# A change to a kernel

A Trainium2 kernel in raw Bass. Each change is traced through the code before it is run; then its result is given, and at the end why.

## The inputs

From the reference program:

~~~python
kernel_name = 'mk_flamingo_gated_d2_seqx_r4_70f2af'
~~~

The reference program's inputs, by name, type and shape:

~~~text
x: float32 [4, 512, 256]
ctx_1024: float32 [4, 64, 256]
mask_1x1xSxS2_ik0: int32 [1, 1, 512, 64]
g_xattn: float32 [2]
g_ffn: float32 [2]
L0_xattn_Wq: float32 [256, 256]
L0_xattn_Wk: float32 [256, 256]
L0_xattn_Wv: float32 [256, 256]
L0_xattn_Wo: float32 [256, 256]
L0_ffn_Wr: float32 [256, 8]
L0_ffn_br: float32 [8]
L0_ffn_W1: float32 [8, 256, 1024]
L0_ffn_b1: float32 [8, 1024]
L0_ffn_W2: float32 [8, 1024, 512]
L0_ffn_b2: float32 [8, 512]
L0_ffn_W3: float32 [8, 512, 256]
L0_ffn_b3: float32 [8, 256]
L1_xattn_Wq_w: float32 [256, 256]
L1_xattn_Wq_b: float32 [256]
L1_xattn_Wk_w: float32 [256, 256]
L1_xattn_Wk_b: float32 [256]
L1_xattn_Wv_w: float32 [256, 256]
L1_xattn_Wv_b: float32 [256]
L1_xattn_Wo_w: float32 [256, 256]
L1_xattn_Wo_b: float32 [256]
L1_ffn_gate_w: float32 [2, 256]
L1_ffn_w1: float32 [2, 256, 1024]
L1_ffn_b1: float32 [2, 1024]
L1_ffn_w2: float32 [2, 1024, 256]
L1_ffn_b2: float32 [2, 256]
L1_ffn_sw1: float32 [256, 1024]
L1_ffn_sb1: float32 [1024]
L1_ffn_sw2: float32 [1024, 256]
L1_ffn_sb2: float32 [256]
~~~

## The kernel

This version passes the check below. Parts that the changes do not touch are left out, as marked.

~~~python
import numpy as np
from contextlib import ExitStack
import concourse.bass as bass
from concourse import mybir
F32 = mybir.dt.float32
F32R = mybir.dt.float32r
BF16 = mybir.dt.bfloat16
I32 = mybir.dt.int32
ALU = mybir.AluOpType
ACT = mybir.ActivationFunctionType
AX = mybir.AxisListType
B, S, D = 4, 512, 256
# ... lines 13 to 15 left out
P = 128
T = B * S
NT = T // P
# ... lines 19 to 22 left out
E0, F1, F2 = 8, 1024, 512
E1, FH = 2, 1024
M1, M2, MH = F1 // P, F2 // P, FH // P
SLOT = 256
HALVES = SLOT // P
SLOTS0 = T // SLOT + E0 - 1
# ... lines 29 to 34 left out
BITS = 4
HIDDEN_BANKS = (2, 3, 6, 7)
# ... lines 37 to 44 left out
def normalise(nc, pool, mv, half, tmp, rstd, shift, step, count):
    def link(ins):
# ... lines 47 to 49 left out
        pool.wait_ge(step, count)
    link(nc.gpsimd.tensor_scalar(half, mv[:, :, 1], EPS, -0.5, ALU.add, ALU.mult))
    for _ in range(3):
# ... lines 53 to 58 left out
def normalise_on_vector(nc, dve, mv, var, tmp, rstd, shift, step, q):
    count = 7 * q
    def link(ins):
# ... lines 62 to 64 left out
        dve.wait_ge(step, count)
# ... lines 66 to 89 left out
def sigmoid_attention(nc, k, io):
# ... lines 91 to 93 left out
    LAST = len(NORMS) - 1
# ... lines 95 to 97 left out
    with ctx:
        def sb(name, shape, dt=F32):
            return ctx.enter_context(nc.sbuf_tensor(f"a_{name}", shape, dt))
# ... lines 101 to 122 left out
        warm = sb("warm", [P, 1])
# ... lines 124 to 129 left out
        wh_ok, wl_ok, kp_done, kT_ok, odd_ok, kzh_ok, kzl_ok = (
            sem(n) for n in ("wh_ok", "wl_ok", "kp_done", "kT_ok", "odd_ok", "kzh_ok", "kzl_ok"))
# ... lines 132 to 150 left out
        ps = k["ps"]
        block = ctx.enter_context(nc.Block(no_gpsimd_drain=True))
        @block.sync
        def _(sp):
# ... lines 155 to 179 left out
        def _(pool):
# ... lines 181 to 222 left out
            for q in range(1, LAST):
# ... lines 224 to 232 left out
                else:
# ... lines 234 to 237 left out
                    if b == 1:
# ... lines 239 to 242 left out
                        pool.dma_start(ex, k["xs0"][bass.ds(e * T, SLOT), :].rearrange("(t p) d -> p t d", p=P)).then_inc(ex_ld, 16)
# ... lines 244 to 246 left out
            pool.sem_inc(early.rows_out, 1)
            scatter(B - 2)
        @block.scalar
        def _(act):
            def input_hi(b):
                act.wait_ge(t1_done, b + 1)
                nc.scalar.activation(k["xT_hi"][:, b % 2], ps[:, 0:2, :], ACT.Copy).then_inc(th1_ok, 1)
            def q_hi(b):
# ... lines 255 to 257 left out
                nc.scalar.activation(qT_hi[:, b % 2], ps[:, 2:4, :], ACT.Copy).then_inc(qh_ok, 1)
# ... lines 259 to 265 left out
            def output_hi(b, c):
# ... lines 267 to 269 left out
                nc.scalar.activation(oT_hi[:, c], ps[:, 6 + c, :], ACT.Copy).then_inc(oh_ok, 1)
            act.wait_ge(i_ok, 5)
            flat = kz_hi[:].rearrange("p c b r a n -> p (c b r a n)").rearrange("p (a n) -> p a n", n=P)
            nc.scalar.activation(flat, k["ident"][:, None, :].to_broadcast([P, KZ // P, P]), ACT.Copy, scale=0.0).then_inc(kz0, 1)
            act.wait_ge(k["ctx_ld"], 16)
            nc.scalar.activation(ctx_hi[:], ctx_raw[:, :, :, None, :].to_broadcast([P, C, B, 2, KEYS]), ACT.Copy).then_inc(ctxh_ok, 1)
            act.wait_ge(wk_ld, 16)
            def weights_hi(w):
                nc.scalar.activation(w_hi[:, w], w_raw[:, w], ACT.Copy).then_inc(wh_ok, 1)
# ... lines 279 to 295 left out
            nc.scalar.activation(kT[:].rearrange("p c b n -> p c (b n)"), ps[:, 4:6, 0:B * KEYS], ACT.Copy).then_inc(kT_ok, 1)
            act.wait_ge(odd_ok, 1)
            act.wait_ge(kT_ok, 1)
            act.wait_ge(kz0, KZ_FILLS)
            def spread(j):
                for a in range(2):
                    r = slice(2 * HD * j, 2 * HD * (j + 1))
                    nc.scalar.activation(kz_hi[r, :, :, j, a, :].rearrange("p c b n -> p (c b) n"),
                                         kT[r].rearrange("p c b n -> p (c b) n"), ACT.Copy, scale=odd[r, a:a + 1]).then_inc(kzh_ok, 1)
# ... lines 305 to 309 left out
            for s in range(B + 1):
# ... lines 311 to 327 left out
                if s >= 1:
# ... lines 329 to 331 left out
                    nc.scalar.activation(xrT[:], ps[:, 0:2, :], ACT.Copy).then_inc(th2_ok, 1)
                if s < B:
                    output_hi(s, 1)
                if s == B - 1:
                    act.wait_ge(et_done, 1)
                    nc.scalar.activation(early.rows, ps[:, 5, :].rearrange("p (c n) -> p c n", c=C), ACT.Copy).then_inc(et_ok, 1)
# ... lines 338 to 342 left out
        def _(dve):
# ... lines 344 to 400 left out
            def place(b, bank):
# ... lines 402 to 462 left out
            for s in range(B + 1):
# ... lines 464 to 471 left out
                if s >= 2:
                    place(s - 2, 4 if s == B else 0)
# ... lines 474 to 486 left out
        def _(pe):
# ... lines 488 to 600 left out
            pe.wait_ge(kT_ok, 1)
# ... lines 602 to 639 left out
class EarlySlot:
# ... lines 641 to 643 left out
    def __init__(self, nc, k, sb):
# ... lines 645 to 648 left out
        self.nc, self.ps = nc, k["ps"]
        self.w1, self.w2, self.w3 = sb("w1_raw", [P, M1, C, P]), sb("w2_raw", [P, M2, M1, P]), sb("w3_raw", [P, M2, D])
        self.star, self.be = sb("star", [1, 1], I32), sb("star_be", [P, M1 + M2])
# ... lines 652 to 654 left out
        self.rows, self.h2 = k["xn"][:, HALVES:HALVES + C], k["xn"][:, TB:TB + M2]
        self.w1_ld, self.w2_ld, self.w3_ld, self.b_ld = (sem(n) for n in ("ew1_ld", "ew2_ld", "ew3_ld", "eb_ld"))
        self.done, self.gelu_ok, self.y_done, self.y_st = (sem(n) for n in ("eh_done", "eg_ok", "ey_done", "ey_st"))
        self.rows_out = sem("rows_out")
    def load(self, sp, io):
        e = sp.value_load(self.star[0:1, 0:1], min_val=0, max_val=E0 - 1)
        sp.dma_start(self.w1[:], io["W1"][bass.ds(e * P, P)]).then_inc(self.w1_ld, 16)
        sp.dma_start(self.be[:], io["b12"][:, bass.ds(e * (M1 + M2), M1 + M2)]).then_inc(self.b_ld, 16)
        sp.dma_start(self.w2[:], io["W2"][bass.ds(e * P, P)]).then_inc(self.w2_ld, 16)
        sp.dma_start(self.w3[:], io["W3"][bass.ds(e * P, P)]).then_inc(self.w3_ld, 16)
# ... lines 665 to 686 left out
    def third_layer(self, pe, parts):
        pe.wait_ge(self.w3_ld, 16)
        for j in parts:
            pe.wait_ge(self.gelu_ok, M1 + j + 1)
            for t in range(HALVES):
                last = self.nc.tensor.matmul(self.result(t), self.h2[:, j, t * P:(t + 1) * P], self.w3[:, j],
                                             start=j == 0, stop=j == M2 - 1)
                if j == M2 - 1:
                    last.then_inc(self.y_done, 1)
    def gelu(self, act, chunks):
        for m in chunks:
# ... lines 698 to 702 left out
            self.nc.scalar.activation(self.hidden(m), self.bank(m), ACT.Gelu, bias=self.be[:, m:m + 1]).then_inc(self.gelu_ok, 1)
class Head:
    AHEAD = 2
    NORMS = 2 * B
    def __init__(self, nc, k, sb, stack):
        def sem(name):
            return stack.enter_context(nc.semaphore(f"h_{name}"))
# ... lines 710 to 721 left out
    def gather(self, pool, b):
        for t in range(b * TB, (b + 1) * TB):
            pool.indirect_dma_start(out=self.k["xn"][:, t, :], out_offset=None, in_=self.k["ys0"],
                                    in_offset=bass.IndirectOffsetOnAxis(ap=self.k["back0"][:, t:t + 1], axis=0)).then_inc(self.yg_ok[b], 16)
# ... lines 726 to 741 left out
    def norm_chain(self, dve, q):
# ... lines 743 to 746 left out
        nc.vector.tensor_scalar(self.rstd[:, q].bitcast(I32), self.var[:].bitcast(I32), -0.5, float(RSQRT_SEED),
# ... lines 748 to 757 left out
def softmax_attention(nc, k, io):
# ... lines 759 to 768 left out
    with ctx:
        def sb(name, shape, dt=F32):
            return ctx.enter_context(nc.sbuf_tensor(f"s_{name}", shape, dt))
        def sem(name):
            return ctx.enter_context(nc.semaphore(f"s_{name}"))
# ... lines 774 to 782 left out
        mask_i, cap = sb("mask_i", [P, TB, KEYS], I32), sb("cap", [P, TB, KEYS])
# ... lines 784 to 803 left out
        ps = k["ps"]
# ... lines 805 to 809 left out
        def _(sp):
# ... lines 811 to 818 left out
                sp.dma_start(f32(sw1_lo(h)), k["fw"][0, E1, :, h * FH:(h + 1) * FH]).then_inc(f1_ld[h], 16)
            sp.wait_ge(s_done, NT // 2)
            for h in range(2):
                sp.dma_start(f32(sw2_lo(h)), k["fw"][1, E1, :, h * FH:(h + 1) * FH]).then_inc(f2_ld[h], 16)
        @block.gpsimd
        def _(pool):
            nc.gpsimd.memset(bo[:], 0.0).then_inc(bo0, 1)
# ... lines 826 to 832 stand in the diff
            pool.wait_ge(yg_ok[2], 16 * TB)
            head.gather(pool, 3)
            for n in range(NT + 1):
                if n < NT:
                    pool.wait_ge(mx_ok, n + 1)
                    nc.gpsimd.tensor_tensor(sc[:, n % 3], sc[:, n % 3], top[:, n % 2, :, None].to_broadcast([P, HEADS, KEYS]),
# ... lines 839 to 852 left out
        def _(act):
# ... lines 854 to 864 left out
            def transposed_hi(b, done, ok):
                act.wait_ge(done, b + 1)
                nc.scalar.activation(k["xT_hi"][:, :, b * S:(b + 1) * S], ps[:, 0:2, :], ACT.Copy).then_inc(ok, 1)
# ... lines 868 to 882 left out
            def weights_hi(w):
                nc.scalar.activation(w_hi[:, w], w_raw[:, 2 + w], ACT.Copy).then_inc(wh_ok, 1)
# ... lines 885 to 891 left out
            for h in range(2):
                act.wait_ge(f1_ld[h], 16)
                nc.scalar.activation(sw1_hi(h), f32(sw1_lo(h)), ACT.Copy).then_inc(f1h_ok, 1)
            for n in range(TICKS):
# ... lines 896 to 901 left out
                if r == 3 and 0 <= b - 1 < B:
# ... lines 903 to 905 left out
                    nc.scalar.activation(oT_hi[:], ps[:, 2:4, :], ACT.Copy).then_inc(oh_ok, 1)
                if n in ROWS_AT:
                    transposed_hi(ROWS_AT[n], t2_done, th2_ok)
                if 2 <= n < NT + 2:
# ... lines 910 to 913 left out
                    nc.scalar.activation(pT[:, :, i * P:(i + 1) * P], ps[:, 4:6, :].rearrange("p a (j q) -> p (a j) q", q=P),
                                         ACT.Copy).then_inc(pc_ok, 1)
# ... lines 916 to 921 left out
                if n == NT:
                    act.wait_ge(s_done, NT)
                    for h in range(2):
                        act.wait_ge(f2_ld[h], 16)
                        nc.scalar.activation(sw2_hi(h), f32(sw2_lo(h)), ACT.Copy).then_inc(f2h_ok, 1)
# ... lines 927 to 929 left out
        def _(dve):
# ... lines 931 to 1044 left out
        def _(pe):
# ... lines 1046 to 1198 left out
def routing_steps(nc, k, L, sb, sem):
    E = E1 if L else E0
    lg, pos, meta, xs = (k[f"{n}{L}"] for n in ("lg", "pos", "meta", "xs"))
# ... lines 1202 to 1206 left out
    if L:
        spare = k["lg0"][:].rearrange("p t e -> p (t e)").rearrange("p (n e t) -> p n e t", e=E, t=NT)
        tot, inside, upto = (spare[:, i] for i in range(3))
        place = spare[:, 3].rearrange("p e t -> p (e t)").rearrange("p (t e) -> p t e", e=E)
    else:
        tot, inside, upto = (sb(n, [P, E, NT])[:] for n in ("tot", "inside", "upto"))
        place = sb("place", [P, NT, E])[:]
# ... lines 1214 to 1220 left out
    word = sb("word", [P, E])
    posf = top
    chain_s, consts, oh_ok, pre_ok, pos_ok, scat, meta_ok = (
        sem(n) for n in ("r_chain", "consts", "oh_ok", "pre_ok", "pos_ok", "scat", "meta_ok"))
    if L:
        exp_step = sem("exp_step")
    ps = k["ps"]
    def on_pool(pool, meanwhile):
        for e in range(E):
            nc.gpsimd.memset(rank[:, e:e + 1], float(E - e)).then_inc(consts, 1)
        for j in range(T // SLOT):
            nc.gpsimd.memset(step[:, j:j + 1], float(j * SLOT)).then_inc(consts, 1)
        nc.gpsimd.memset(ones[:], 1.0).then_inc(consts, 1)
        nc.gpsimd.memset(ends[:, 0:1], 0.0).then_inc(consts, 1)
        nc.gpsimd.memset(seen[:, 0:1], 0.0).then_inc(consts, 1)
        nc.gpsimd.memset(meta[:], 0).then_inc(consts, 1)
        nc.gpsimd.memset(inside, 1.0).then_inc(consts, 1)
        pool.wait_ge(consts, E + T // SLOT + 5)
        nc.gpsimd.memset(inside[:, :, 0:1], 0.0).then_inc(consts, 1)
        meanwhile()
        pool.wait_ge(pos_ok, 1)
        for t in range(NT):
            pool.indirect_dma_start(out=xs, out_offset=bass.IndirectOffsetOnAxis(ap=pos[:, t:t + 1], axis=0),
# ... lines 1244 to 1249 left out
    def on_dve(dve, between=lambda step: None):
# ... lines 1251 to 1261 left out
        dve.wait_ge(consts, E + T // SLOT + 6)
# ... lines 1263 to 1280 left out
        link(nc.vector.scalar_tensor_tensor(out=word[:], in0=ends[:, 1:E + 1], scalar=float(1 << BITS), in1=ends[:, 0:E],
                                            op0=ALU.mult, op1=ALU.add))
        link(nc.vector.scalar_tensor_tensor(out=word[:], in0=seen[:, 0:E], scalar=float(1 << 2 * BITS), in1=word[:],
                                            op0=ALU.mult, op1=ALU.add))
        nc.vector.tensor_copy(meta[0:1, 0:E], word[0:1, :]).then_inc(meta_ok, 1)
# ... lines 1286 to 1290 left out
        link(nc.vector.tensor_tensor(place, ps[:, 0, 0:NT * E].rearrange("p (t e) -> p t e", e=E),
                                     tot.rearrange("p e t -> p t e"), ALU.add))
        link(nc.vector.tensor_tensor(place, place, oh[:], ALU.mult))
        link(nc.vector.tensor_reduce(posf[:], place, AX.X, ALU.add))
# ... lines 1295 to 1301 left out
def slots_of(nc, eng, meta, e, most):
    word = eng.value_load(meta[0:1, bass.ds(e, 1)], min_val=0, max_val=(((E0 << BITS) + most) << BITS) + most)
    why = "the table is built with these bounds"
    n0 = nc.s_assert_within(eng.snap(word & ((1 << BITS) - 1)), 0, most - 1, skip_runtime_bounds_check_because=why)
    n1 = nc.s_assert_within(eng.snap((word >> BITS) & ((1 << BITS) - 1)), 0, most, skip_runtime_bounds_check_because=why)
    v = nc.s_assert_within(eng.snap(word >> 2 * BITS), 0, E0, skip_runtime_bounds_check_because=why)
    return n0, n1, v
def experts_phase(nc, k, io):
    BL = M1 + M2
    UNIT_BITS = (E0 * T // P).bit_length() - 1
    ctx = ExitStack()
    with ctx:
        def sb(name, shape, dt=F32):
            return ctx.enter_context(nc.sbuf_tensor(f"e_{name}", shape, dt))
# ... lines 1316 to 1322 left out
        w3_hi, w3_lo = (sb(n, [P, M2, D], F32R) for n in ("w3_hi", "w3_lo"))
        w2_hi, w2_lo = (k[n][:].rearrange("p b c n -> p (b c n)").rearrange("p (m j n) -> p m j n", m=M2, j=M1) for n in ("kz_hi", "kz_lo"))
# ... lines 1325 to 1330 left out
        RING = len(HIDDEN_BANKS)
# ... lines 1332 to 1334 left out
        warm = sb("warm", [P, 2])
        be, be_next = sb("be", [P, BL]), sb("be_next", [P, BL])
# ... lines 1337 to 1339 left out
        h32 = sb("h32", [P, RING, SLOT])
        h_hi, h_lo = sb("h_hi", [P, BL, SLOT], F32R), sb("h_lo", [P, BL, SLOT], F32R)
        yo = k["xn"][:, 0:HALVES]
        b_ld, w1_ld, w3_ld, xg_ld = (sem(n) for n in ("b_ld", "w1_ld", "w3_ld", "xg_ld"))
        y_st = k["y0_st"]
# ... lines 1345 to 1347 left out
        ps, meta, xs, ys = k["ps"], k["meta0"], k["xs0"], k["ys0"]
        LAST, UNITS, BLOCKS = B - 1, T // SLOT, T // P
# ... lines 1350 to 1352 left out
        step, over = sb("r_step", [P, BLOCKS]), sb("r_over", [P, E0, BLOCKS])
        slots, some, ends, seen, ones, word = (sb(n, [P, w]) for n, w in (
            ("r_slots", E0), ("r_some", E0), ("r_ends", E0 + 1), ("r_prior", E0 + 1), ("r_ones", E0), ("r_word", E0)))
        spare, count = sb("r_spare", [P, E0]), sb("r_count", [P, SLOTS0 + 1])
        past, rowf = sb("r_past", [P, SLOTS0 + 1, E0]), sb("r_rowf", [P, SLOTS0 + 1])
        rows = sb("r_rows", [1, SLOTS0 + 1], I32)
        skip, visit, visit_ok = sb("r_skip", [P, SLOTS0 + 1, E0]), sb("r_visit", [1, SLOTS0 + 1], I32), sem("visit_ok")
        rest, full, origin = sb("r_rest", [P, E0]), sb("r_full", [P, E0]), sb("r_start", [P, 2])
        counted, early_at, early_ok = sb("r_counted", [P, SLOTS0 + 1]), sb("r_early", [1, 1], I32), sem("early_ok")
        bounds, posy = sb("r_bounds", [P, E0]), sb("r_posy", [P, NT])
# ... lines 1363 to 1373 stand in the diff
        xu = sb("xu", [P, D])
        yu, hu, w1u = sb("yu", [P, D]), sb("hu", [P, BL, P]), sb("w1u", [P, M1, C, P])
        b3u, one = sb("b3u", [1, D]), sb("one", [1, P])
        u1_ld, u2_ld, u3_ld, ux_ld, ub3_ld = sem("u1_ld"), [sem(f"u2_ld{a}") for a in range(2)], sem("u3_ld"), sem("ux_ld"), sem("ub3_ld")
        ub1_ld, ub2_ld = sem("ub1_ld"), sem("ub2_ld")
        ut_done, ug_ok, uhb_done, ugelu_ok, uy_done, uy_used = (
            sem(n) for n in ("ut_done", "ug_ok", "uhb_done", "ugelu_ok", "uy_done", "uy_used"))
# ... lines 1381 to 1387 left out
        kb_ld, kp_done, vp_done, kT_ok, kTh_ok, kTl_ok = (sem(n) for n in ("kb_ld", "kp_done", "vp_done", "kT_ok", "kTh_ok", "kTl_ok"))
# ... lines 1389 to 1394 left out
        yu_st = k["yu_st"]
        UNIT_BANK = 1
        WORDS = (2 * SLOTS0 + 2 << UNIT_BITS) - 1
        def unit_word(eng, u):
            word = eng.value_load(words[0:1, bass.ds(u, 1)], min_val=0, max_val=WORDS)
            why = "the table is built with these bounds"
            block = nc.s_assert_within(eng.snap(word & ((1 << UNIT_BITS) - 1)), 0, E0 * BLOCKS - 1, skip_runtime_bounds_check_because=why)
            place = nc.s_assert_within(eng.snap(word >> UNIT_BITS), 0, 2 * SLOTS0 + 1, skip_runtime_bounds_check_because=why)
            return block, place
        def unit_expert(eng, u):
            return eng.value_load(whose[0:1, bass.ds(u, 1)], min_val=0, max_val=E0 - 1)
        def unit_count(eng):
            return eng.value_load(meta[0:1, E0 + 2:E0 + 3], min_val=1, max_val=E0)
        block = ctx.enter_context(nc.Block(no_gpsimd_drain=True))
        @block.sync
        def _(sp):
            sp.wait_ge(meta_ok, 4)
            sp.wait_ge(early.done, M1)
            with sp.Fori(0, E0) as e:
                n0, n1, v = slots_of(nc, sp, meta, e, SLOTS0)
                with sp.If(n0 < n1):
                    sp.wait_ge(w1l_ok, v * W1Q + 1)
                    sp.dma_start(w1_raw[:], io["W1"][bass.ds(e * P, P)]).then_inc(w1_ld, 16)
                    sp.wait_ge(be_ok, v + 1)
                    sp.dma_start(be_next[:], io["b12"][:, bass.ds(e * BL, BL)]).then_inc(b_ld, 16)
                    sp.wait_ge(xg_ld, 16)
                    sp.wait_ge(early.done, BL)
                    for h in range(2):
                        sp.wait_ge(w2l_ok, v * M2 + (h + 1) * M2 // 2)
                        cols = slice(h * M2 // 2, (h + 1) * M2 // 2)
                        sp.dma_start(w2_raw[:, cols], io["W2"][bass.ds(e * P, P), cols]).then_inc(w2_ld[h], 16)
                    sp.wait_ge(w3l_ok, v + 1)
                    sp.wait_ge(early.y_done, HALVES)
                    sp.dma_start(w3_raw[:], io["W3"][bass.ds(e * P, P)]).then_inc(w3_ld, 16)
                sp.end_ifs()
            visits = sp.value_load(meta[0:1, E0:E0 + 1], min_val=1, max_val=E0)
            sp.wait_ge(be_ok, visits + 1)
            sp.dma_start(be_next[:, 0:M1], io["b12"][:, 0:M1]).then_inc(w1_ld, 16)
            sp.dma_start(be_next[:, M1:BL], io["b12"][:, M1:BL]).then_inc(b_ld, 16)
            for which in range(2):
                for f in range(E1 + 1):
                    if which and f == 0:
                        sp.wait_ge(w2l_ok, visits * M2 + M2)
# ... lines 1438 to 1443 left out
            sp.wait_ge(rows_ok, 4)
            block, _ = unit_word(sp, 0)
            sp.dma_start(xu[:], xs[bass.ds(block * P, P), :]).then_inc(ux_ld, 16)
            units = unit_count(sp)
            with sp.Fori(0, units) as u:
                e = unit_expert(sp, u)
                ahead, _ = unit_word(sp, u + 1)
                sp.wait_ge(uhb_done, u * BL + M1)
# ... lines 1452 to 1457 stand in the diff
                    sp.dma_start(w2_raw[:, cols], io["W2"][bass.ds(e * P, P), cols]).then_inc(u2_ld[a], 16)
# ... lines 1459 to 1467 stand in the diff
            def bucket_of(s):
                block = pool.value_load(rows[0:1, bass.ds(s, 1)], min_val=0, max_val=E0 * UNITS)
                return xs[bass.ds(block * SLOT, SLOT), :].rearrange("(t p) d -> p t d", p=P)
            def result_in_front_of(s):
                place = pool.value_load(result_at[0:1, bass.ds(s, 1)], min_val=0, max_val=2 * SLOTS0 + 1)
                return ys[bass.ds(place * P, SLOT), :].rearrange("(t p) d -> p t d", p=P)
            def slot(s, e=None):
# ... lines 1475 to 1477 left out
                if e is not None:
                    pool.dma_start(b3e[:], io["b3"][:, bass.ds(e * D, D)]).then_inc(b3_ld, 16)
                pool.dma_start(result_in_front_of(s), yo).then_inc(y_st, 16)
            for j in range(BLOCKS):
                nc.gpsimd.memset(step[:, j:j + 1], float(j * P)).then_inc(consts, 1)
            nc.gpsimd.memset(ones[:], 1.0).then_inc(consts, 1)
            nc.gpsimd.memset(ends[:, 0:1], 0.0).then_inc(consts, 1)
            nc.gpsimd.memset(seen[:, 0:1], 0.0).then_inc(consts, 1)
            nc.gpsimd.memset(first[:, 0:1], 0.0).then_inc(consts, 1)
# ... lines 1487 to 1492 stand in the diff
            for j in range(SLOTS0 + 1):
                nc.gpsimd.memset(count[:, j:j + 1], float(j)).then_inc(consts, 1)
            pool.wait_ge(r_pos_ok, 1)
            for t in range(LAST * TB, NT):
                pool.indirect_dma_start(out=xs, out_offset=bass.IndirectOffsetOnAxis(ap=k["pos0"][:, t:t + 1], axis=0),
                                        in_=k["xn"][:, t, :], in_offset=None).then_inc(k["scat0"], 16)
            nc.clear_and_free_semaphores(k["spent"])
            nc.gpsimd.memset(warm[:], 0.0).then_inc(zero_ok, 1)
            e = pool.value_load(early.star[0:1, 0:1], min_val=0, max_val=E0 - 1)
            pool.dma_start(b3e[:], io["b3"][:, bass.ds(e * D, D)]).then_inc(b3_ld, 16)
            pool.wait_ge(rows_ok, 1)
# ... lines 1504 to 1508 left out
            pool.sem_inc(yu_st, 16)
# ... lines 1510 to 1513 left out
            with pool.Fori(0, E0) as e:
                n0, n1, v = slots_of(nc, pool, meta, e, SLOTS0)
# ... lines 1516 to 1523 left out
            pool.dma_start(result_in_front_of(n1), yo).then_inc(y_st, 16)
            pool.wait_ge(early_ok, 1)
            place = pool.value_load(early_at[0:1, 0:1], min_val=HALVES, max_val=2 * SLOTS0)
            pool.wait_ge(y_used, HALVES)
            pool.dma_start(ys[bass.ds(place * P, SLOT), :].rearrange("(t p) d -> p t d", p=P), early.y).then_inc(early.y_st, 16)
            pool.wait_ge(gate_ok, 1)
            pool.wait_ge(need_ok, 1)
            needs = [pool.value_load(meta[0:1, E0 + 3 + b:E0 + 4 + b], min_val=0, max_val=E0) for b in range(Head.AHEAD)]
# ... lines 1532 to 1538 stand in the diff
        @block.scalar
        def _(act):
            def slot(s, v=None):
                for m in range(BL):
                    act.wait_ge(hb_done, s * BL + m + 2)
                    act.wait_ge(hl_ok, s * BL + m + 1)
                    nc.scalar.activation(h32[:, m % RING], ps[:, HIDDEN_BANKS[m % RING], 0:SLOT], ACT.Gelu,
                                         bias=be[:, m:m + 1]).then_inc(gelu_ok, 1)
                    if v is not None and m in W2_AT:
# ... lines 1548 to 1550 left out
                        nc.scalar.activation(w2_hi[:, i], w2_raw[:, i], ACT.Copy).then_inc(w2h_ok, 1)
                    if v is not None and m == W3_AT:
                        act.wait_ge(w3_ld, 16 * v + 16)
                        act.wait_ge(y_done, (s + 1) * HALVES + 1)
                        nc.scalar.activation(w3_hi[:], w3_raw[:], ACT.Copy).then_inc(w3h_ok, 1)
                    if m == M1 - 1:
                        transposed(s + 1)
            def transposed(s):
                act.wait_ge(gt_done, s + 1)
# ... lines 1560 to 1566 stand in the diff
                    w = slice(h * Q1, (h + 1) * Q1)
                    nc.scalar.activation(w1_hi[:, w], w1_raw[:, w], ACT.Copy).then_inc(w1h_ok, 1)
            early.gelu(act, range(early.SPLIT, BL))
            act.wait_ge(zero_ok, 1)
            first_weights(0)
            transposed(0)
            act.wait_ge(meta_ok, 4)
            with act.Fori(0, E0) as e:
                n0, n1, v = slots_of(nc, act, meta, e, SLOTS0)
                with act.If(n0 < n1):
                    nc.scalar.activation(warm[:, 1:2], warm[:, 0:1], ACT.Gelu)
                    act.wait_ge(be_ok, v + 2)
                    slot(n0, v)
                    with act.If(n0 + 1 < n1):
                        with act.Fori(n0 + 1, n1) as s:
                            slot(s)
                    act.end_ifs()
                    first_weights(v + 1)
                act.end_ifs()
# ... lines 1586 to 1597 stand in the diff
                    if m == M1:
                        act.wait_ge(ub2_ld, 16 * u + 16)
                    act.wait_ge(uhb_done, u * BL + BL + m + 1)
                    nc.scalar.activation(hu[:, m], ps[:, HIDDEN_BANKS[m % RING], 0:P], ACT.Gelu,
# ... lines 1602 to 1612 stand in the diff
                dve.wait_ge(gh_ok, s + 1)
                nc.vector.tensor_tensor(gT_lo[:], ps[:, 0, :].rearrange("p (c n) -> p c n", c=C), f32(gT_hi[:]),
                                        ALU.subtract).then_inc(gl_ok, 1)
            def finish(s, loads):
                dve.wait_ge(b3_ld, 16 * loads)
                dve.wait_ge(y_st, 16 * s)
# ... lines 1619 to 1621 left out
            def slot(s, v, first):
                for m in range(BL):
                    n = s * BL + m
                    dve.wait_ge(gelu_ok, n + 1 + RING)
                    nc.vector.tensor_copy(h_hi[:, m], h32[:, m % RING]).then_inc(hh_ok, 1)
                    dve.wait_ge(hh_ok, n + 1)
                    nc.vector.tensor_tensor(h_lo[:, m], h32[:, m % RING], f32(h_hi[:, m]), ALU.subtract).then_inc(hl_ok, 1)
                    if m == FINISH_AT and not first:
                        finish(s, v + 2)
                    if first:
                        for i in W2_LOW_AT.get(m, ()):
                            dve.wait_ge(w2h_ok, v * M2 + i + 1)
# ... lines 1634 to 1639 left out
            for start, by in ((hl_ok, RING), (w1l_ok, 1), (w2l_ok, M2), (w3l_ok, 1), (be_ok, 1)):
                dve.sem_inc(start, by)
# ... lines 1642 to 1651 left out
            dve.wait_ge(consts, CONSTS)
            link(nc.vector.tensor_tensor(rest[:], ps[:, 1, TB * E0:(TB + 1) * E0], early.gap[:], ALU.add))
            link(nc.vector.tensor_tensor(over[:], rest[:, :, None].to_broadcast([P, E0, BLOCKS]),
                                         step[:, None, :].to_broadcast([P, E0, BLOCKS]), ALU.is_gt))
# ... lines 1656 to 1662 left out
            link(nc.vector.scalar_tensor_tensor(out=word[:], in0=ends[:, 1:E0 + 1], scalar=float(1 << BITS), in1=ends[:, 0:E0],
                                                op0=ALU.mult, op1=ALU.add))
            link(nc.vector.scalar_tensor_tensor(out=word[:], in0=seen[:, 0:E0], scalar=float(1 << 2 * BITS), in1=word[:],
                                                op0=ALU.mult, op1=ALU.add))
            nc.vector.tensor_copy(meta[0:1, 0:E0], word[0:1, :]).then_inc(meta_ok, 1)
# ... lines 1668 to 1673 left out
            link(nc.vector.scalar_tensor_tensor(out=counted[:], in0=count[:], scalar=origin[:, 0:1], in1=count[:], op0=ALU.is_ge, op1=ALU.add))
            link(nc.vector.tensor_scalar(spare[:], full[:], -1.0, float(UNITS), ALU.mult, ALU.add))
            link(nc.vector.tensor_tensor(past[:], count[:, :, None].to_broadcast([P, SLOTS0 + 1, E0]),
                                         ends[:, None, 1:E0 + 1].to_broadcast([P, SLOTS0 + 1, E0]), ALU.is_ge))
            link(nc.vector.tensor_tensor(skip[:], past[:], spare[:, None, :].to_broadcast([P, SLOTS0 + 1, E0]), ALU.mult))
            link(nc.vector.tensor_reduce(rowf[:], skip[:], AX.X, ALU.add))
            link(nc.vector.tensor_tensor(rowf[:], rowf[:], counted[:], ALU.add))
            nc.vector.tensor_copy(rows[:], rowf[0:1, :]).then_inc(rows_ok, 1)
            link(nc.vector.tensor_tensor(skip[:], past[:], half[:, None, :].to_broadcast([P, SLOTS0 + 1, E0]), ALU.mult))
            link(nc.vector.tensor_reduce(rowf[:], skip[:], AX.X, ALU.add))
            link(nc.vector.scalar_tensor_tensor(out=rowf[:], in0=counted[:], scalar=float(HALVES), in1=rowf[:], op0=ALU.mult, op1=ALU.add))
            nc.vector.tensor_scalar(result_at[:, 1:SLOTS0 + 2], rowf[0:1, :], float(HALVES), None, ALU.add).then_inc(rows_ok, 1)
            link(nc.vector.tensor_tensor(past[:], past[:], some[:, None, :].to_broadcast([P, SLOTS0 + 1, E0]), ALU.mult))
# ... lines 1687 to 1689 left out
            link(nc.vector.tensor_tensor_scan(first[:, 1:E0 + 1], ones[:], blocks[:], 0.0, ALU.mult, ALU.add))
            link(nc.vector.tensor_scalar(word_u[:], count[:, 0:E0], float(BLOCKS), float(HALVES << UNIT_BITS), ALU.mult, ALU.add))
            link(nc.vector.scalar_tensor_tensor(out=word_u[:], in0=full[:], scalar=float(HALVES + (HALVES << UNIT_BITS)), in1=word_u[:],
                                                op0=ALU.mult, op1=ALU.add))
            link(nc.vector.scalar_tensor_tensor(out=word_u[:], in0=first[:, 0:E0], scalar=float(1 << UNIT_BITS), in1=word_u[:],
                                                op0=ALU.mult, op1=ALU.add))
# ... lines 1696 to 1705 stand in the diff
                                         bounds[:, None, :].to_broadcast([P, NT, E0]), ALU.is_ge))
            link(nc.vector.tensor_tensor(after[:], after[:], spare[:, None, :].to_broadcast([P, NT, E0]), ALU.mult))
            link(nc.vector.tensor_reduce(gone[:], after[:], AX.X, ALU.add))
            link(nc.vector.tensor_scalar(gone[:], gone[:], -float(P), float(SLOT), ALU.mult, ALU.add))
            link(nc.vector.tensor_tensor(posy[:], posy[:], gone[:], ALU.add))
            nc.vector.tensor_copy(k["back0"][:], posy[:]).then_inc(rows_ok, 1)
# ... lines 1712 to 1734 left out
            with dve.Fori(0, E0) as e:
                n0, n1, v = slots_of(nc, dve, meta, e, SLOTS0)
                with dve.If(n0 < n1):
# ... lines 1738 to 1743 left out
                    dve.wait_ge(gelu_ok, n1 * BL + RING)
# ... lines 1745 to 1756 left out
            for m in range(C):
                last = nc.vector.tensor_scalar(kT.rearrange("p (b c n) -> p b c n", b=B, c=C)[:, :, m, :],
                                               ps[:, UNIT_BANK, m * B * KEYS:(m + 1) * B * KEYS].rearrange("p (b n) -> p b n", b=B),
                                               bk[:, m:m + 1], None, ALU.add)
            last.then_inc(kT_ok, 1)
            dve.wait_ge(kT_ok, 1)
# ... lines 1763 to 1784 left out
        def _(pe):
# ... lines 1786 to 1792 left out
            def slot(s, v):
                pe.wait_ge(gl_ok, s + 1)
                for m in range(M1):
                    if m % Q1 == 0:
                        pe.wait_ge(w1l_ok, W1Q * v + m // Q1 + 2)
                    pe.wait_ge(gelu_ok, s * BL + m + 1)
                    for c in range(C):
                        last = mm3(nc, ps[:, HIDDEN_BANKS[m % RING], 0:SLOT], w1_hi[:, m, c], w1_lo[:, m, c], gT_hi[:, c], gT_lo[:, c], c == 0, c == C - 1)
                    last.then_inc(hb_done, 1)
                transpose_slot(s + 1)
                for m in range(M2):
                    pe.wait_ge(gelu_ok, s * BL + M1 + m + 1)
                    out = ps[:, HIDDEN_BANKS[m % RING], 0:SLOT]
                    if m == 0:
                        pe.wait_ge(w2h_ok, v * M2 + 1)
                        for j in range(M1):
                            pe.wait_ge(hl_ok, s * BL + j + 1 + RING)
                            nc.tensor.matmul(out, w2_hi[:, m, j], h_hi[:, j], start=j == 0, stop=False)
                            nc.tensor.matmul(out, w2_hi[:, m, j], h_lo[:, j], start=False, stop=False)
                    pe.wait_ge(w2l_ok, (v + 1) * M2 + m + 1)
# ... lines 1813 to 1819 left out
                pe.wait_ge(y_used, HALVES * s + 2)
                for j in range(M2):
                    pe.wait_ge(hl_ok, s * BL + M1 + j + 1 + RING)
                    for t in range(HALVES):
                        r = slice(t * P, (t + 1) * P)
                        last = mm3(nc, ps[:, 4 + t, 0:D], h_hi[:, M1 + j, r], h_lo[:, M1 + j, r], w3_hi[:, j], w3_lo[:, j], j == 0, j == M2 - 1)
                        if j == M2 - 1:
# ... lines 1827 to 1833 stand in the diff
            ranked, below, ones = ps[:, 1, 0:TB * E0].rearrange("p (t e) -> p t e", e=E0), k["below"][:], k["ones_b"][:]
            nc.tensor.matmul(ps[:, 1, TB * E0:(TB + 1) * E0], ones, k["r_seen"], start=True, stop=False)
            for i in range(TB):
                nc.tensor.matmul(ps[:, 1, TB * E0:(TB + 1) * E0], ones, r_oh[:, i], start=False, stop=i == TB - 1)
            rank_rows(nc, ranked, below, ones, r_oh[:], k["r_seen"], k["r_base"]).then_inc(r_ranked, 1)
            for m in range(M2):
                early.second_layer(pe, m)
            pe.wait_ge(meta_ok, 4)
            transpose_slot(0)
            early.third_layer(pe, range(M2))
            pe.wait_ge(visit_ok, 1)
            total = pe.value_load(meta[0:1, E0 + 1:E0 + 2], min_val=1, max_val=SLOTS0)
            with pe.Fori(0, total) as s:
                v = pe.value_load(visit[0:1, bass.ds(s, 1)], min_val=0, max_val=E0 - 1)
                slot(s, v)
            def transpose_unit(u):
                pe.wait_ge(ux_ld, 16 * u + 16)
                for c in range(C):
                    last = nc.tensor.transpose(ps[:, 0, c * P:(c + 1) * P], xu[:, c * P:(c + 1) * P], k["ident"][:])
# ... lines 1853 to 1858 stand in the diff
                    last = nc.tensor.matmul(ps[:, UNIT_BANK, m * B * KEYS:(m + 1) * B * KEYS], k["w_raw"][:, 0, c, m * P:(m + 1) * P],
                                            k["ctx_raw"][:, c].rearrange("p b n -> p (b n)"), start=c == 0, stop=c == C - 1)
            last.then_inc(kp_done, 1)
            pe.wait_ge(y_used, HALVES * total + HALVES)
            pe.wait_ge(twice_ok, 1)
            for b in range(B):
# ... lines 1865 to 1868 left out
            units = unit_count(pe)
            with pe.Fori(0, units) as u:
                pe.wait_ge(ug_ok, u + 1)
                pe.wait_ge(u1_ld, 16 * u + 16)
                for m in range(M1):
                    pe.wait_ge(ugelu_ok, u * BL + m + 1)
                    for c in range(C):
                        last = nc.tensor.matmul(ps[:, HIDDEN_BANKS[m % RING], 0:P], w1u[:, m, c], guT[:, c], start=c == 0, stop=c == C - 1)
                    last.then_inc(uhb_done, 1)
                transpose_unit(u + 1)
                for m in range(M2):
                    if m % (M2 // 2) == 0:
                        pe.wait_ge(u2_ld[m // (M2 // 2)], 16 * u + 16)
                    pe.wait_ge(ugelu_ok, u * BL + M1 + m + 1)
                    for j in range(M1):
                        if m == 0:
                            pe.wait_ge(ugelu_ok, u * BL + j + 1 + RING)
                        last = nc.tensor.matmul(ps[:, HIDDEN_BANKS[m % RING], 0:P], w2_raw[:, m, j], hu[:, j], start=j == 0, stop=j == M1 - 1)
                    last.then_inc(uhb_done, 1)
                pe.wait_ge(u3_ld, 16 * u + 16)
                pe.wait_ge(uy_used, u + 1)
                pe.wait_ge(kT_ok, 1)
                for j in range(M2):
                    pe.wait_ge(ugelu_ok, u * BL + M1 + j + 1 + RING)
                    nc.tensor.matmul(ps[:, UNIT_BANK, 0:D], hu[:, M1 + j], w3_raw[:, j], start=j == 0, stop=False)
                pe.wait_ge(ub3_ld, 16 * u + 16)
                nc.tensor.matmul(ps[:, UNIT_BANK, 0:D], one[:], b3u[:], start=False, stop=True).then_inc(uy_done, 1)
def last_ffn_phase(nc, k, io, out):
    FF = E1 + 1
    UNITS = T // SLOT
    PB = UNITS // B
    ctx = ExitStack()
    with ctx:
        def sb(name, shape, dt=F32):
            return ctx.enter_context(nc.sbuf_tensor(f"f_{name}", shape, dt))
        def sem(name):
            return ctx.enter_context(nc.semaphore(f"f_{name}"))
# ... lines 1906 to 1930 left out
        RING = len(HIDDEN_BANKS)
# ... lines 1932 to 1934 left out
        b_ld, wh_ok, wl_ok, xg_ld, y_st, got, x_ok, o_st = (
            sem(n) for n in ("b_ld", "wh_ok", "wl_ok", "xg_ld", "y_st", "got", "x_ok", "o_st"))
# ... lines 1937 to 1940 left out
        ps, meta, xs, ys = k["ps"], k["meta1"], k["xs1"], k["ys1"]
# ... lines 1942 to 1948 left out
        def _(sp):
# ... lines 1950 to 1960 left out
        def _(pool):
            def slot(s):
                pool.wait_ge(gt_done, s + 1)
                pool.dma_start(xg, xs[bass.ds((s + 1) * SLOT, SLOT), :].rearrange("(t p) d -> p t d", p=P)).then_inc(xg_ld, 16)
                pool.wait_ge(y_used, HALVES * (s + PB) + HALVES + 2)
                pool.dma_start(ys[bass.ds(s * SLOT, SLOT), :].rearrange("(t p) d -> p t d", p=P), yo).then_inc(y_st, 16)
            route.pool(pool, lambda: nc.gpsimd.memset(tick[:], 0.0).then_inc(tick_ok, 1))
            pool.dma_start(ys[SLOTS1 * SLOT:(SLOTS1 + 1) * SLOT, :].rearrange("(t p) d -> p t d", p=P), yg[:, 0:HALVES, :]).then_inc(y_st, 16)
            pool.dma_start(xg, xs[0:SLOT, :].rearrange("(t p) d -> p t d", p=P)).then_inc(xg_ld, 16)
            pool.wait_ge(route.meta_ok, 2)
            for e in range(E1):
                n0, n1, _ = slots_of(nc, pool, meta, e, SLOTS1)
# ... lines 1973 to 1976 left out
            pool.wait_ge(y_st, n1 * 16 + 16)
# ... lines 1978 to 1981 left out
            for t in range(NT):
                if t % 4 == 0 and t:
                    pool.wait_ge(got, 16 * t)
                pool.indirect_dma_start(out=yg[:, t, :], out_offset=None, in_=ys,
                                        in_offset=bass.IndirectOffsetOnAxis(ap=k["pos1"][:, t:t + 1], axis=0)).then_inc(got, 16)
        @block.scalar
        def _(act):
            def weights_hi(n):
                act.wait_ge(w_ld[n % LOADS], 16 * (n // LOADS + 1))
                hi, lo = parts(n)
                nc.scalar.activation(hi, f32(lo), ACT.Copy).then_inc(wh_ok, 1)
            def hidden(q, f, between=lambda m: None):
                for m in range(MH):
                    act.wait_ge(hb_done, q * MH + m + 1)
                    act.wait_ge(hl_ok, q * MH + m + 1)
                    nc.scalar.activation(h32[:, m % RING], ps[:, HIDDEN_BANKS[m % RING], 0:SLOT], ACT.Relu,
                                         bias=b1[:, f * MH + m:f * MH + m + 1]).then_inc(relu_ok, 1)
                    between(m)
            def transposed(s):
                act.wait_ge(gt_done, s + 1)
                nc.scalar.activation(gT_hi[:], ps[:, 0, :].rearrange("p (c n) -> p c n", c=C), ACT.Copy).then_inc(gh_ok, 1)
            act.sem_inc(relu_ok, RING)
# ... lines 2004 to 2008 left out
            for e in range(E1):
                n0, n1, _ = slots_of(nc, act, meta, e, SLOTS1)
# ... lines 2011 to 2018 left out
        def _(dve):
# ... lines 2020 to 2032 left out
            def hidden(q, between=lambda m: None):
                for m in range(MH):
                    n = q * MH + m
                    dve.wait_ge(relu_ok, n + 1 + RING)
                    nc.vector.tensor_copy(h_hi[:, m], h32[:, m % RING]).then_inc(hh_ok, 1)
                    dve.wait_ge(hh_ok, n + 1)
                    nc.vector.tensor_tensor(h_lo[:, m], h32[:, m % RING], f32(h_hi[:, m]), ALU.subtract).then_inc(hl_ok, 1)
# ... lines 2040 to 2051 left out
            dve.sem_inc(hl_ok, RING)
            dve.sem_inc(y_used, 2)
# ... lines 2054 to 2072 left out
            for e in range(E1):
                n0, n1, _ = slots_of(nc, dve, meta, e, SLOTS1)
                with dve.If(n0 < n1):
                    with dve.Fori(n0, n1) as s:
                        hidden(s + PB)
                        transposed(s + 1)
                        dve.wait_ge(y_st, 16 * s + 16)
# ... lines 2080 to 2095 left out
            dve.sem_inc(x_ok, 1)
        @block.tensor
        def _(pe):
# ... lines 2099 to 2105 left out
            def unit(q, f, xh, xl, between=lambda: None):
                for m in range(MH):
                    pe.wait_ge(relu_ok, q * MH + m + 1)
                    w = slice(m * P, (m + 1) * P)
                    for c in range(C):
                        last = mm3(nc, ps[:, HIDDEN_BANKS[m % RING], 0:SLOT], *w1(f, c, w), xh(c), xl(c), c == 0, c == C - 1)
                    last.then_inc(hb_done, 1)
                between()
                for t in range(HALVES):
                    pe.wait_ge(y_used, HALVES * q + t + 1)
                    r = slice(t * P, (t + 1) * P)
                    for j in range(MH):
                        if t == 0:
                            pe.wait_ge(hl_ok, q * MH + j + 1 + RING)
                        last = mm3(nc, ps[:, 4 + t, 0:D], h_hi[:, j, r], h_lo[:, j, r], *w2(f, j), j == 0, j == MH - 1)
                    last.then_inc(y_done, 1)
            def shared(q, u):
                unit(q, E1, lambda c: k["xT_hi"][:, c, bass.ds(u * SLOT, SLOT)],
                     lambda c: k["xT_lo"][:, c, bass.ds(u * SLOT, SLOT)])
# ... lines 2125 to 2138 left out
            for e in range(E1):
                n0, n1, _ = slots_of(nc, pe, meta, e, SLOTS1)
# ... lines 2141 to 2147 left out
def build(nc, io, out):
    ctx = ExitStack()
    with ctx:
        def sb(name, shape, dt=F32):
            return ctx.enter_context(nc.sbuf_tensor(name, shape, dt))
        k = {
            "ps": ctx.enter_context(nc.psum_tensor("psum", [P, 8, 512], F32)),
# ... lines 2155 to 2163 left out
            "pos0": sb("pos0", [P, NT], I32), "pos1": sb("pos1", [P, NT], I32),
            "meta0": sb("meta0", [1, E0 + 5], I32), "meta1": sb("meta1", [1, E1 + 1], I32),
        }
        k["spent"] = []
        table = k["lg1"][:].rearrange("p t e -> p (t e)")
        k["r_rank"] = table[:, 0:E0]
        k["r_seen"], k["r_base"] = (table[:, a:a + E0 // 2].bitcast(BF16) for a in (E0, 2 * E0))
        k["back0"] = k["pos1"]
        k["scat0"], k["y0_st"], k["yu_st"] = (ctx.enter_context(nc.semaphore(n)) for n in ("scat0", "y0_st", "yu_st"))
        k["wa_ld"], k["ctx_ld"] = (ctx.enter_context(nc.semaphore(n)) for n in ("wa_ld", "ctx_ld"))
        k["fw"] = nc.dram_tensor("fw", (2, E1 + 1, P, 2 * FH), F32, kind="Internal").ap()
        for n, rows in (("xs0", E0 * T + SLOT), ("ys0", (SLOTS0 + 2) * SLOT), ("xs1", (SLOTS1 + 1) * SLOT), ("ys1", (SLOTS1 + 1) * SLOT)):
# ... lines 2176 to 2180 left out
        with ExitStack() as outer:
            def osb(name, shape, dt=F32):
                return outer.enter_context(nc.sbuf_tensor(name, shape, dt))
            k["zeros"] = osb("zeros", [P, 1024 // P * D])
            k["early"] = EarlySlot(nc, k, osb)
            with ExitStack() as inner:
                def isb(name, shape, dt=F32):
                    return inner.enter_context(nc.sbuf_tensor(name, shape, dt))
# ... lines 2189 to 2200 left out
def kernel(**inputs):
# ... lines 2202 to 2216 left out
    arrays = {
# ... lines 2218 to 2228 left out
        "W2": column_blocks(split_rows(a["L0_ffn_W2"])).reshape(E0 * P, M2, M1, P),
# ... lines 2230 to 2247 left out
~~~

## The check

Each version is built for the chip and then run in the instruction-level simulator with its race detector on. The run must end, and the outputs must be finite and agree with the reference within bounds. A version can fail by a data race, a semaphore race, a deadlock, NaN or inf, wrong values, a read of memory that it has not written, or a refusal by the build. The simulator fills memory that was never written with NaN and refuses most reads of bytes that still belong to an earlier tile.

## Change 1, to the kernel above

~~~diff
--- before.py
+++ after.py
@@ -826,7 +826,7 @@
             nc.gpsimd.memset(gate[:], 0.0).then_inc(gate_ok, 1)
             pool.wait_ge(gate_ok, 1)
             units = pool.value_load(k["meta0"][0:1, E0 + 2:E0 + 3], min_val=1, max_val=E0)
-            pool.wait_ge(k["yu_st"], units * 16 + 16)
+            pool.wait_ge(k["yu_st"], units * 16 + 32)
             nc.gpsimd.tensor_tensor(gate[:, 1:2], gate[:, 0:1], gate[:, 0:1], ALU.add).then_inc(gate_ok, 1)
             pool.wait_ge(gate_ok, 2)
             head.gather(pool, 2)
@@ -1363,11 +1363,12 @@
         after, gone = sb("r_after", [P, NT, E0]), sb("r_gone", [P, NT])
         consts, r_link, r_oh_ok, r_ranked, r_pos_ok, meta_ok, rows_ok = (
             sem(n) for n in ("consts", "r_link", "r_oh_ok", "r_ranked", "r_pos_ok", "meta_ok", "rows_ok"))
-        CONSTS = BLOCKS + SLOTS0 + 1 + E0 + 8
+        CONSTS = BLOCKS + SLOTS0 + 1 + E0 + 9
         blocks, half, first, upto, word_u = (sb(n, [P, w]) for n, w in (
             ("r_blocks", E0), ("r_half", E0), ("r_first", E0 + 1), ("r_upto", E0 + 1), ("r_wordu", E0)))
         mine, theirs, wordf = sb("r_mine", [P, E0 + 2, E0]), sb("r_theirs", [P, E0 + 2, E0]), sb("r_wordf", [P, E0 + 2])
-        words, whose = (sb(n, [1, E0 + 2], I32) for n in ("r_words", "r_whose"))
+        shifted, whose = sb("r_words", [1, E0 + 3], I32), sb("r_whose", [1, E0 + 2], I32)
+        words = shifted[:, 1:]
         result_at = sb("r_result", [1, SLOTS0 + 2], I32)
         beu1, beu2 = sb("beu1", [P, M1]), sb("beu2", [P, M2])
         guT = sb("guT", [P, C, P])
@@ -1452,6 +1453,7 @@
                 sp.dma_start(w1u[:], io["W1"][bass.ds(e * P, P)]).then_inc(u1_ld, 16)
                 sp.wait_ge(uhb_done, u * BL + M1 + 1)
                 sp.dma_start(beu1[:], io["b12"][:, bass.ds(e * BL, M1)]).then_inc(ub1_ld, 16)
+                sp.dma_start(xu[:], xs[bass.ds(ahead * P, P), :]).then_inc(ux_ld, 16)
                 for a in range(2):
                     sp.wait_ge(uhb_done, u * BL + M1 + (a + 1) * M2 // 2)
                     cols = slice(a * M2 // 2, (a + 1) * M2 // 2)
@@ -1459,9 +1461,7 @@
                 sp.wait_ge(uy_done, u + 1)
                 sp.dma_start(w3_raw[:], io["W3"][bass.ds(e * P, P)]).then_inc(u3_ld, 16)
                 sp.dma_start(beu2[:], io["b12"][:, bass.ds(e * BL + M1, M2)]).then_inc(ub2_ld, 16)
-                sp.wait_ge(ut_done, u + 1)
                 sp.dma_start(b3u[:], io["b3"][0:1, bass.ds(e * D, D)]).then_inc(ub3_ld, 16)
-                sp.dma_start(xu[:], xs[bass.ds(ahead * P, P), :]).then_inc(ux_ld, 16)
             sp.wait_ge(fw_st, 16 * 2 * (E1 + 1))
         @block.gpsimd
         def _(pool):
@@ -1487,6 +1487,7 @@
             nc.gpsimd.memset(upto[:, 0:1], 0.0).then_inc(consts, 1)
             nc.gpsimd.memset(result_at[:], 0).then_inc(consts, 1)
             nc.gpsimd.memset(meta[:], 0).then_inc(consts, 1)
+            nc.gpsimd.memset(shifted[:, 0:1], 0).then_inc(consts, 1)
             nc.gpsimd.memset(one[:], 1.0).then_inc(consts, 1)
             for e in range(E0):
                 nc.gpsimd.memset(bounds[:, e:e + 1], float((e + 1) * T)).then_inc(consts, 1)
@@ -1532,7 +1533,7 @@
             pool.wait_ge(y_st, n1 * 16 + 16)
             pool.wait_ge(early.y_st, 16)
             for b in range(Head.AHEAD):
-                pool.wait_ge(yu_st, needs[b] * 16 + 16)
+                pool.wait_ge(yu_st, needs[b] * 16 + 32)
                 nc.gpsimd.tensor_tensor(gate[:, 1:2], gate[:, 0:1], gate[:, 0:1], ALU.add).then_inc(gate_ok, 1)
                 pool.wait_ge(gate_ok, b + 2)
                 head.gather(pool, b)
@@ -1560,7 +1561,6 @@
                 nc.scalar.activation(gT_hi[:], ps[:, 0, :].rearrange("p (c n) -> p c n", c=C), ACT.Copy).then_inc(gh_ok, 1)
             act.sem_inc(gelu_ok, RING)
             act.sem_inc(ugelu_ok, RING)
-            act.sem_inc(uy_used, 1)
             def first_weights(v):
                 act.wait_ge(w1_ld, 16 * v + 16)
                 for h in range(1, W1Q):
@@ -1586,12 +1586,20 @@
             def unit_transposed(u):
                 act.wait_ge(ut_done, u + 1)
                 nc.scalar.activation(guT[:], ps[:, 0, 0:C * P].rearrange("p (c n) -> p c n", c=C), ACT.Copy).then_inc(ug_ok, 1)
+            def result_before(u):
+                word = act.value_load(shifted[0:1, bass.ds(u, 1)], min_val=0, max_val=WORDS)
+                place = nc.s_assert_within(act.snap(word >> UNIT_BITS), 0, 2 * SLOTS0 + 1, skip_runtime_bounds_check_because="the table is built with these bounds")
+                act.wait_ge(uy_done, u + 1)
+                act.wait_ge(yu_st, 16 * u + 16)
+                nc.scalar.activation(yu[:], ps[:, UNIT_BANK, 0:D], ACT.Copy).then_inc(uy_used, 1)
+                act.wait_ge(uy_used, u + 1)
+                act.dma_start(ys[bass.ds(place * P, P), :], yu[:]).then_inc(yu_st, 16)
             unit_transposed(0)
             act.wait_ge(rows_ok, 4)
+            act.wait_ge(y_st, 16)
             units = unit_count(act)
+            nc.scalar.activation(warm[:, 1:2], warm[:, 0:1], ACT.Gelu)
             with act.Fori(0, units) as u:
-                _, place = unit_word(act, u)
-                nc.scalar.activation(warm[:, 1:2], warm[:, 0:1], ACT.Gelu)
                 for m in range(BL):
                     if m == 0:
                         act.wait_ge(ub1_ld, 16 * u + 16)
@@ -1602,11 +1610,9 @@
                                          bias=beu1[:, m:m + 1] if m < M1 else beu2[:, m - M1:m - M1 + 1]).then_inc(ugelu_ok, 1)
                     if m == M1 - 1:
                         unit_transposed(u + 1)
-                act.wait_ge(uy_done, u + 2)
-                act.wait_ge(yu_st, 16 * u + 16)
-                nc.scalar.activation(yu[:], ps[:, UNIT_BANK, 0:D], ACT.Copy).then_inc(uy_used, 1)
-                act.wait_ge(uy_used, u + 2)
-                act.dma_start(ys[bass.ds(place * P, P), :], yu[:]).then_inc(yu_st, 16)
+                    if m == RING - 1:
+                        result_before(u)
+            result_before(units)
         @block.vector
         def _(dve):
             def transposed(s):
@@ -1696,10 +1702,10 @@
             link(nc.vector.tensor_tensor(mine[:], count[:, 0:E0 + 2, None].to_broadcast([P, E0 + 2, E0]),
                                          upto[:, None, 0:E0].to_broadcast([P, E0 + 2, E0]), ALU.is_equal))
             link(nc.vector.tensor_tensor(mine[:], mine[:], half[:, None, :].to_broadcast([P, E0 + 2, E0]), ALU.mult))
-            for of_e, table in ((word_u[:], words), (count[:, 0:E0], whose)):
+            for of_e, table in ((word_u[:], words), (count[:, 0:E0], whose[:])):
                 link(nc.vector.tensor_tensor(theirs[:], mine[:], of_e[:, None, :].to_broadcast([P, E0 + 2, E0]), ALU.mult))
                 link(nc.vector.tensor_reduce(wordf[:], theirs[:], AX.X, ALU.add))
-                nc.vector.tensor_copy(table[:], wordf[0:1, :]).then_inc(rows_ok, 1)
+                nc.vector.tensor_copy(table, wordf[0:1, :]).then_inc(rows_ok, 1)
             link(nc.vector.tensor_scalar(spare[:], blocks[:], -1.0, float(BLOCKS), ALU.mult, ALU.add))
             link(nc.vector.tensor_copy(posy[:], k["pos0"][:]))
             link(nc.vector.tensor_tensor(after[:], posy[:, :, None].to_broadcast([P, NT, E0]),
@@ -1827,7 +1833,7 @@
                             last.then_inc(y_done, 1)
             pe.sem_inc(hb_done, 1)
             pe.sem_inc(y_done, HALVES + 1)
-            pe.sem_inc(uhb_done, BL)
+            pe.sem_inc(uhb_done, M1)
             pe.sem_inc(uy_done, 1)
             early.first_layer(pe, range(early.SPLIT, M1))
             pe.wait_ge(r_oh_ok, 1)
@@ -1853,6 +1859,8 @@
                 last.then_inc(ut_done, 1)
             pe.wait_ge(gl_ok, total + 1)
             transpose_unit(0)
+            pe.wait_ge(ut_done, 1)
+            pe.sem_inc(uhb_done, M2)
             pe.wait_ge(k["wa_ld"], 32)
             for m in range(C):
                 for c in range(C):
~~~

### Trace

1. The hunks, in order.
 - Softmax pool: the `yu_st` threshold goes from `units * 16 + 16` to `units * 16 + 32`.
 - Expert tables: `CONSTS` grows by 1. `words` becomes `shifted[:, 1:]`, a view of a `[1, E0 + 3]` int32 tensor.
 - SP loop: the `xu` load moves up to just after `beu1`, and the `ut_done` wait is removed.
 - Pool: `shifted[:, 0:1]` is set to 0 with an increment of `consts`. The gate waits become `needs[b] * 16 + 32`.
 - ACT: the initial `uy_used` increment is dropped, `result_before(u)` is added, and it is called at `m == RING - 1` and once after the loop. `y_st >= 16` is awaited, and the warm Gelu moves out of the loop.
 - DVE: the table copies take access patterns.
 - PE: the initial `uhb_done` is `M1`, then `M2` more after `transpose_unit(0)` and a wait on `ut_done`.

2. Constants and the shifted table. P is 128, so F1=1024 gives M1=8 and F2=512 gives M2=4; BL=12, E0=8, RING=4. The pool's `consts` increments are BLOCKS for `step`, SLOTS0+1 for `count`, E0 for `bounds`, and singly `ones`, `ends`, `seen`, `first`, `upto`, `result_at`, `meta`, `one` and now `shifted`: nine. That equals `E0 + 9` plus the other terms. DVE waits for `CONSTS` before it writes the tables, and ACT waits for `rows_ok` 4, so entry 0 is written before ACT loads it. `shifted` has 11 entries: DVE writes 1 to 10 from `wordf[0:1, :]` with 10 elements, so shapes agree. `result_before(units)` indexes at most 8. Unit u's word is `shifted[u + 1]`, so `result_before(u)` fetches unit u-1's place, as intended. The extra 4 bytes are negligible.

3. Is the delayed store counted correctly? The pool supplies 16 on `yu_st`. `result_before(u)` waits for `16 * u + 16`, copies, then stores with +16. With units=1: call 0 waits 16 and leaves 32; call 1 waits 32 and leaves 48. The softmax wait is 1*16+32=48. With units=8 there are nine stores and 16+144=160, equal to 8*16+32. For `needs[b]` = n, units 0..n-1 are stored by calls 1..n, ending at 16+16(n+1)=16n+32. With n=0 the value 32 means only the dummy store. The Trainium skill's page on DMA warns that two transfers sharing one semaphore can satisfy a wait early; here each store is issued only after the previous store's full count, so that does not arise. The same wait protects `yu` from being overwritten during a store.

4. `uy_used` and `uy_done`. PE gives `uy_done` an initial 1, so call 0 passes. Its copy makes `uy_used` 1, and PE unit 0 needs `uy_used >= 1` before writing bank 1. Unit 0 then makes `uy_done` 2; call 1 waits 2, reads bank 1 and raises `uy_used` to 2; unit 1 waits for 2. For unit 5, call 5 waits for 6, which unit 4 supplied. The call after the loop waits for units+1, supplied by the last unit. Removing the initial increment therefore matches the dummy copy.

5. Can this hang? In unit u, ACT stops after the fourth Gelu until `uy_done` is u+1. It has already seen `uhb_done` for unit u's m=3, which PE produces after unit u-1's final matmul, so that condition is met. PE unit 0 needs call 0, which needs `y_st >= 16`. The pool's expert loop and the line `pool.dma_start(result_in_front_of(n1), yo).then_inc(y_st, 16)` supply it without needing any unit. SP's `uy_done` wait for `w3_raw` is unchanged. No cycle follows.

6. `uhb_done` and `xu`. For u=0 SP waits 8 for `w1u`, then 9 for `beu1` and now the `xu` refill. Only 8 exists until PE has passed `pe.wait_ge(ut_done, 1)` and added 4. Could the sequencer's increment fire before the transpose finishes? The explicit `ut_done` wait prevents it, since that increment is attached to the transpose. The total is then 12, which meets the W2 waits of 10 and 12 and keeps ACT's base `u * BL + BL + m + 1`. `transpose_unit(0)` itself needs `ux_ld` 16, issued before SP's loop, so delaying W2 closes no loop.

7. For u=1 the wait is 12+8+1=21: initial 12, eight from unit 0's first layer, and one from its m=8 matmul. `transpose_unit(1)` stands between the first layer and m=8. The Trainium skill's TensorE page states that matmuls start and complete in program order, and a transpose is a matmul, so 21 implies `xu` has been read. The last trip, u=7, waits 93 and follows `transpose_unit(7)` likewise. Each `ux_ld` load follows a transpose that had awaited the previous load, and the final one is awaited by `transpose_unit(units)`.

8. The removed `ut_done` wait also stood before `b3u`. Its old reader is the matmul carrying `uy_done`; `sp.wait_ge(uy_done, u + 1)` still precedes that load, so `b3u` is safe.

9. What does call 0 read and write? Place 0 comes from the zero entry, so `ys[0:128]` receives a dummy. The pool's store in slot 0 also goes to `result_at[0]` = 0, over rows 0 to 255. Are these two writes ordered? The new `act.wait_ge(y_st, 16)` follows that first store. A later store cannot supply partial counts, because `finish(1)` waits for `y_st` 16 before refilling `yo`. The places of real results are at least HALVES: `result_at` adds HALVES, `word_u` starts from `HALVES << UNIT_BITS`, and the early place has minimum HALVES. Gather rows receive `+ SLOT`, so the dummy rows are not consumed.

10. Bank 1 in call 0. ACT has waited for `uhb_done` 16, after the key projection matmuls into `UNIT_BANK`, so PE's printed writes there precede the read. The next printed write comes after `pe.wait_ge(uy_used, u + 1)` and `pe.wait_ge(kT_ok, 1)`. The contents are ordinary finite products or earlier full-bank results.

11. One point remains: DVE's `kT` read of the same bank is not ordered with ACT's dummy read by a printed wait. The Trainium skill's PSUM page says simultaneous reads from two engines collide on silicon. DVE's `kT` read waits for `kp_done`; ACT reaches the read only after PE has passed the waits on `y_used` and `twice_ok`, the `for b in range(B)` block, four first-layer chunks and four Gelus. Where `twice_ok` is raised is left out, so a formal order cannot be shown. Neither access changes data, and overlap in time looks unlikely.

12. Neighbours on ACT: `warm[:, 1:2]` is written once before the loop, and the Copy inside the loop needs no other table, since the ScalarE page lists copy in every set. PSUM to SBUF by ScalarE and a store by ACT's DMA queue are legal. The final `result_before(units)` store may be outstanding at the end, as its consumers wait for the raised `yu_st` count.

13. No definite fault emerges. The riskiest new access is the dummy read of bank 1 and its store to place 0; `uhb_done`, `uy_used` and `act.wait_ge(y_st, 16)` order their conflicting writes. The residual risk is the unordered read against DVE in step 11. The forecast is a pass.

Verdict before the run: it passes the check (chance of passing: 77 in 100).

### Result

The version failed with a data race.

~~~text
PsumBankConflict: PSUM bank conflict (core 0): DVE READ(psum) and the earlier Activation READ(psum) both use PSUM bank 1, partitions 0-31, and nothing orders them: the earlier instruction is Activation instruction #216 and engine DVE is only synchronized with Activation instructions through #209.
Prior Instruction I-2476 : ACT Activation wait:S[yu_st]>=R[Activation_tmp_2438] out=[dt.float32@e_yu_set:[[256, 128], [1, 256]]] in=[dt.float32@psum_set+512:[[4096, 128], [1, 256]], 0, 1, 0] func=ActivationFunctionType.Copy  update:S[e_uy_used]++1
Current Instruction I-3020 : DVE TensorScalarPtr wait:S[e_kp_done]>=1 out=[dt.float32@e_xg_set:[[512, 128], [128, 4], [1, 64]]] in=[dt.float32@psum_set+512:[[4096, 128], [1, 256]], dt.float32@e_bk_set:[[2, 128], [1, 1]]] op0=AluOpType.add reverse0=False op1=AluOpType.bypass reverse1=False apply_transpose=False is_tensor_scalar_addr=False is_scalar_tensor_tensor=False is_tensor_tensor_scan=False negate_second_output=False 
~~~

## Trying a fix

Step 11 found it: Activation #216 is call 0's dummy read of `UNIT_BANK`; DVE, synchronized only through #209, still reads that bank for `kT`. The old read followed `uy_done` 2, hence PE's `kT_ok` wait. `result_before` must wait for `kT_ok` itself.

~~~diff
--- before.py
+++ after.py
@@ -1591,4 +1591,5 @@
                 place = nc.s_assert_within(act.snap(word >> UNIT_BITS), 0, 2 * SLOTS0 + 1, skip_runtime_bounds_check_because="the table is built with these bounds")
                 act.wait_ge(uy_done, u + 1)
+                act.wait_ge(kT_ok, 1)
                 act.wait_ge(yu_st, 16 * u + 16)
                 nc.scalar.activation(yu[:], ps[:, UNIT_BANK, 0:D], ACT.Copy).then_inc(uy_used, 1)
~~~

`kT_ok` is raised by the last DVE read of the projection, so call 0 then follows every one; later calls find it already raised. The projection and `kp_done` precede PE's unit loop and need no dummy copy, so no printed cycle forms. Counts and space stay the same. The remaining risks are a left-out DVE wait ahead of `kT`, a left-out user of bank 1, or a second fault in the moved loads or the dummy store. Chance of passing: 84 in 100.

The patched version passed the check.

The pass confirms that `kT_ok`, awaited in `result_before`, orders the two reads and closes no cycle in the checked run; the patched version was not run on a chip. It cures the fault. In unit 0, ACT's Gelus after the fourth can no longer overlap DVE's `kT` reads. Later calls repeat a wait already met. One wait beside `act.wait_ge(y_st, 16)`, before the loop, would also order them, but would hold back the first four Gelus too; that form was not run, and some of the DVE's lines before its `kT` reads are left out.

## Why change 1 failed

The deciding rule is in the message and on the Trainium skill's PSUM page: two engines on one bank and quadrant conflict when nothing orders them, two reads included. Before the change, ACT's first copy out of the bank waited for a PE result issued after PE's own `kT_ok` wait, and that protected DVE's reads.

On a chip, the page measures ScalarE-read against VectorE-read as raising the collision and returning wrong data when they overlap. ACT's value is a dummy, but a damaged DVE read would corrupt `kT`. Whether they would overlap in time: not run.

The trace in hindsight. Step 11 found the exact pair and the rule, then dismissed it: "Neither access changes data, and overlap in time looks unlikely." The check demands an order, not a likely distance in time, and the page cited there says colliding readers mostly get wrong data. Step 13 then ranked this as "residual risk" and forecast a pass.

Two printed facts pointed to it, although the line that raises `twice_ok` is left out. PE waits `pe.wait_ge(kT_ok, 1)` before its unit's write to the bank; the new call 0 had no such wait. The removed line was `act.wait_ge(uy_done, u + 2)`, while call 0 passes at 1, which `pe.sem_inc(uy_done, 1)` supplies. Step 4 checked the counts but not this order. Step 10 spoke only of PE's writes. The patched version puts the missing order back at call 0.

To carry over. When a change adds or moves an access to a PSUM bank, a dummy read included, list every other engine's access to the same bank and quadrant, reads too, and find the wait that orders each pair; a count that an engine's starting increment meets orders nothing which that engine, or any other, does afterwards.
